# A change to a kernel

A Trainium2 kernel in raw Bass. Each change is traced through the code before it is run; then its result is given, and at the end why.

## The kernel

This version passes the check below.

~~~python
from contextlib import ExitStack
import concourse.bass as bass
from concourse import mybir
F32 = mybir.dt.float32
F32R = mybir.dt.float32r
I32 = mybir.dt.int32
ALU = mybir.AluOpType
ACT = mybir.ActivationFunctionType
AX = mybir.AxisListType
P = 128
SLOTS = 32
ONEHOT = [10, 11, 16, 17, 18]
GROUPS = [[(0, 4)], [(4, 4)], [(12, 4)], [(19, 4)], [(23, 4)], [(8, 2)]]
def features(group):
    return [f + k for f, n in group for k in range(n)]
def plan_steps(T, NU, NOH, NG, ND):
    steps = []
    for n in range(NOH):
        steps.append(("hot", 0, n))
        if 1 <= n <= NG:
            steps.append(("group", 0, n - 1))
    steps += [("group", 0, g) for g in range(NOH - 1, NG)]
    later = [("hot", 1, n) for n in range(NOH)]
    for t in range(T):
        chains = [c for c in ((t - 1,) if t <= ND else ()) if c >= 0] + ([t] if t >= ND else [])
        groups = [("group", t + 1, g) for g in range(NG)] if t + 1 < T else []
        for u in range(NU):
            steps.append(("gram", t, u))
            if t == 0 and u == 1:
                steps.append(later.pop(0))
        for c in chains:
            steps += groups[:1] + [("l1", c)] + groups[1:2] + [("h1", c)] + groups[2:3] + [("l2", c)]
            groups = groups[3:]
        while groups or later:
            steps += [later.pop(0)] if later else []
            steps += groups[:1]
            groups = groups[1:]
    return steps
def dlrm_tower(nc, dense, ids, tables, w1, b1, w2, b2, w3, out):
    B, D = dense.shape
    NF = len(tables) + 1
    N1, N2 = w2.shape
    T = B // P
    HT = T // 2
    HB = HT * P
    NCOL = NF - 1
    NQ = (NCOL + 3) // 4
    GB = 4
    UG = 8
    UB = GB * UG
    NU = P // UB
    GC = GB * NCOL
    BK = 512
    NOH = len(ONEHOT)
    R8 = 8
    RP = tables[ONEHOT[0] - 1].shape[0] // R8
    NG = len(GROUPS)
    NPAIR = NF * (NF - 1) // 2
    ACT_ONLY = 1
    ND = 2
    ACT_CHUNKS = (2, 4, 7)
    OHB = 16
    RAW = 2
    gathered = [f for g in GROUPS for f in features(g) if f]
    assert D == P and N1 == BK and sorted(gathered + ONEHOT) == list(range(1, NF))
    assert all(tables[f - 1].shape[0] == R8 * RP for f in ONEHOT) and w1.shape[0] == 2 * D + NPAIR
    steps = plan_steps(T, NU, NOH, NG, ND)
    banked = [s for s in steps if s[0] in ("hot", "group", "h1")]
    def bank_of(s):
        return banked.index(s) % 2
    def stored_by_act(s):
        return s[0] != "group" or s[1] == 1 or s[2] % 2 == 1
    def stored_count(s):
        return sum(stored_by_act(b) == stored_by_act(s) for b in banked[:banked.index(s) + 1])
    def pair_row(i):
        return D + i * NF - i * (i + 1) // 2
    def pair_runs():
        for i in range(NCOL):
            n, j = pair_row(i) - D, i + 1
            while j < NF:
                k = min(NF - j, P - n % P)
                yield i, j, k, n // P, n % P
                n, j = n + k, j + k
    PACKS = len(list(pair_runs()))
    NK = NPAIR // P + 1
    KR = NPAIR - (NK - 1) * P
    assert 64 <= KR < 96
    def act_stores(t, q):
        return q >= (0, 2, 2, 2)[t]
    def act_builds(h, c):
        return h == 0 and c in ACT_CHUNKS
    def chunks_built(h, n, c, on_act):
        return sum(act_builds(a, k) == on_act
                   for a in range(h + 1) for m in range(NOH if a < h else n + 1)
                   for k in range(R8 if (a, m) != (h, n) else c + 1))
    def next_hot(s):
        m = s[1] * NOH + s[2] + 1
        return (m // NOH, m % NOH) if m < 2 * NOH else None
    def chunk_no(h, n, c):
        return (h * NOH + n) * R8 + c
    with ExitStack() as ctx:
        def sb(name, shape, dt=F32):
            return ctx.enter_context(nc.sbuf_tensor(name, shape, dt))
        def sem(name):
            return ctx.enter_context(nc.semaphore(name))
        ids_i = sb("ids_i", [P, T, NF - 1], I32)
        ids_f = sb("ids_f", [P, T, NF - 1])
        ids_t = sb("ids_t", [NF - 1, B], F32R)
        x_rows = sb("x_rows", [P, T, D])
        rows = sb("rows", [P, 2, len(gathered), D])
        emb_t = sb("emb_t", [P, T, P, SLOTS])
        z = sb("z", [P, 2, NQ, P])
        w_pair = sb("w_pair", [P, NQ, N1])
        zd = sb("zd", [P, 2, NK, P])
        w_d = sb("w_d", [P, NK, N1])
        w_x = sb("w_x", [P, N1])
        w_2 = sb("w_2", [P, N1 // P, N2])
        w_3 = sb("w_3", [P, N2])
        b_2 = sb("b_2", [1, N2])
        ones = sb("ones", [1, P])
        zeros = sb("zeros", [P, 1])
        ident = sb("ident", [P, P])
        ident_r = sb("ident_r", [NF - 1, NF - 1], F32R)
        row_i = sb("row_i", [P, R8], I32)
        row_no = sb("row_no", [P, R8])
        neg_row = sb("neg_row", [P, R8])
        tab = sb("tab", [P, RAW, R8, D])
        tab_hi = sb("tab_hi", [P, NOH, R8, D], F32R)
        tab_lo = sb("tab_lo", [P, NOH, R8, D], F32R)
        hot = sb("hot", [P, OHB, HB], F32R)
        away = sb("away", [P, 2, HB])
        h1 = sb("h1", [P, N1])
        w_xb = h1
        h1_t = sb("h1_t", [P, N1 // P, P])
        h2w = sb("h2w", [P, N2])
        y = sb("y", [P, T])
        ps = ctx.enter_context(nc.psum_tensor("ps", [P, 8, BK], F32))
        ROT, GRAM, H = 0, 2, 6
        IDV, IDA = (2, 6), 4
        ids_in = sem("ids_in")
        x_in = sem("x_in")
        tab_in = [sem(f"tab_in{n}") for n in range(NOH)]
        w_pair_in = sem("w_pair_in")
        w_d_in = sem("w_d_in")
        zd_in = [sem(f"zd_in{t}") for t in range(ND)]
        w_x_in = sem("w_x_in")
        w_2_in = sem("w_2_in")
        small_in = sem("small_in")
        rows_in = [[sem(f"rows_in{t}_{g}") for g in range(NG)] for t in range(T)]
        y_out = sem("y_out")
        zeros_ready = sem("zeros_ready")
        w_pair_zeroed = sem("w_pair_zeroed")
        ident_zeroed = sem("ident_zeroed")
        ident_ready = sem("ident_ready")
        row_i_ready = sem("row_i_ready")
        row_no_ready = sem("row_no_ready")
        pads_ready = sem("pads_ready")
        ids_f_ready = sem("ids_f_ready")
        ids_t_ps = sem("ids_t_ps")
        ids_t_ready = sem("ids_t_ready")
        w_x_ready = sem("w_x_ready")
        ids_bc_dve = sem("ids_bc_dve")
        ids_bc_act = sem("ids_bc_act")
        hi_ready = sem("hi_ready")
        lo_ready = sem("lo_ready")
        hot_dve = sem("hot_dve")
        away_ready = sem("away_ready")
        hot_act = sem("hot_act")
        hot_used = sem("hot_used")
        group_ps = sem("group_ps")
        stored_dve = sem("stored_dve")
        stored_act = sem("stored_act")
        gram_ps = sem("gram_ps")
        z_dve = sem("z_dve")
        z_act = sem("z_act")
        l1_ps = sem("l1_ps")
        h1_ready = sem("h1_ready")
        h1_t_ps = sem("h1_t_ps")
        l2_ps = sem("l2_ps")
        h2w_ready = sem("h2w_ready")
        y_ready = sem("y_ready")
        def wait_stored(eng, s):
            eng.wait_ge(stored_act if stored_by_act(s) else stored_dve, stored_count(s))
        def wait_z(eng, units):
            eng.wait_ge(z_act, units)
            if units > ACT_ONLY * NU:
                eng.wait_ge(z_dve, units - ACT_ONLY * NU)
        def wait_z_free(eng, t):
            if t - 2 < ND:
                eng.wait_ge(zd_in[t - 2], 16 * PACKS)
            else:
                eng.wait_ge(l1_ps, t - 1)
        def z_copies(t, u):
            bank = GRAM + 2 * (u % 2)
            for q in range(GB):
                for r in range(4):
                    nq = len(range(r, NCOL, 4))
                    src = ps[32 * q:32 * q + SLOTS, bank:bank + 2, 0:4 * GC].rearrange(
                        "p k (g c) -> p k g c", g=4)[:, :, :, q * NCOL + r:(q + 1) * NCOL:4]
                    dst = z[32 * r:32 * r + SLOTS, t % 2, 0:nq, u * UB:(u + 1) * UB].rearrange(
                        "p n (k g b) -> p k g b n", k=2, b=GB)[:, :, :, q, :]
                    yield q, src, dst
        def group_copies(s):
            _, t, g = s
            m = 0
            for f0, n in GROUPS[g]:
                yield (emb_t[:, t, :, f0:f0 + n],
                       ps[:, ROT + bank_of(s), m * P:(m + n) * P].rearrange("p (f b) -> p b f", f=n))
                m += n
        block = ctx.enter_context(nc.Block())
        @block.sync
        def _(sp):
            sp.dma_start(ids_i[:], ids.rearrange("(t p) f -> p t f", p=P)).then_inc(ids_in, 16)
            for n, f in enumerate(ONEHOT):
                if n >= RAW:
                    sp.wait_ge(lo_ready, n - RAW + 1)
                sp.dma_start(tab[0:RP, n % RAW], tables[f - 1].rearrange("(p c) d -> p c d", c=R8)).then_inc(tab_in[n], 16)
            sp.dma_start(w_x[:], w1[0:D, :]).then_inc(w_x_in, 16)
            sp.dma_start(w_xb[:], w1[D + NPAIR:, :]).then_inc(w_x_in, 16)
            sp.dma_start(w_d[:, 0:NK - 1, :], w1[D:D + (NK - 1) * P, :].rearrange("(k p) n -> p k n", p=P)).then_inc(w_d_in, 16)
            sp.dma_start(w_d[0:KR, NK - 1, :], w1[D + (NK - 1) * P:D + NPAIR, :]).then_inc(w_d_in, 16)
            sp.dma_start(w_d[KR:KR + 1, NK - 1, :], b1.rearrange("(a n) -> a n", a=1)).then_inc(w_d_in, 16)
            sp.dma_start(w_2[:], w2.rearrange("(c p) n -> p c n", p=P)).then_inc(w_2_in, 16)
            sp.dma_start(b_2[:], b2.rearrange("(a n) -> a n", a=1)).then_inc(small_in, 16)
            sp.dma_start(w_3[:], w3.rearrange("n a -> a n").to_broadcast([P, N2])).then_inc(small_in, 16)
            sp.wait_ge(w_pair_zeroed, 1)
            for i in range(NCOL):
                at = 32 * (i % 4)
                sp.dma_start(w_pair[at + i + 1:at + NF, i // 4, :],
                             w1[pair_row(i):pair_row(i) + NF - 1 - i, :]).then_inc(w_pair_in, 16)
            at = 32 * (NCOL % 4)
            sp.dma_start(w_pair[at:at + 1, NQ - 1, :], b1.rearrange("(a n) -> a n", a=1)).then_inc(w_pair_in, 16)
            sp.wait_ge(pads_ready, 1)
            for t in range(ND):
                wait_z(sp, (t + 1) * NU)
                for i, j, n, k, p in pair_runs():
                    at = 32 * (i % 4) + j
                    sp.dma_start(zd[p:p + n, t % 2, k, :], z[at:at + n, t % 2, i // 4, :]).then_inc(zd_in[t], 16)
            for t in range(T):
                sp.wait_ge(y_ready, t + 1)
                sp.dma_start(out[t * P:(t + 1) * P, :], y[:, t:t + 1]).then_inc(y_out, 16)
            sp.wait_ge(y_out, 16 * T)
        @block.gpsimd
        def _(pool):
            nc.gpsimd.memset(ident[:], 0.0).then_inc(ident_zeroed, 1)
            nc.gpsimd.iota(row_i[:], pattern=[[1, R8]], base=0, channel_multiplier=R8).then_inc(row_i_ready, 1)
            pool.wait_ge(ident_zeroed, 1)
            nc.gpsimd.affine_select(out=ident[:], in_=ident[:], compare_op=ALU.not_equal, fill=1.0, base=0,
                                    pattern=[[-1, P]], channel_multiplier=1).then_inc(ident_ready, 1)
            pool.wait_ge(ids_in, 16)
            for t in range(T):
                if t >= 2:
                    pool.wait_ge(group_ps, (t - 1) * NG)
                for g, group in enumerate(GROUPS):
                    for f in features(group):
                        if f:
                            pool.indirect_dma_start(
                                out=rows[:, t % 2, gathered.index(f), :], out_offset=None, in_=tables[f - 1],
                                in_offset=bass.IndirectOffsetOnAxis(ids_i[:, t, f - 1:f], 0),
                            ).then_inc(rows_in[t][g], 16)
        @block.scalar
        def _(act):
            act.dma_start(x_rows[:], dense.rearrange("(t p) d -> p t d", p=P)).then_inc(x_in, 16)
            act.wait_ge(zeros_ready, 1)
            nc.scalar.copy(w_pair[:].rearrange("p k n -> p (k n)"),
                           zeros[:].to_broadcast([P, NQ * N1])).then_inc(w_pair_zeroed, 1)
            def split_hi(n):
                act.wait_ge(tab_in[n], 16)
                nc.scalar.copy(tab_hi[0:RP, n], tab[0:RP, n % RAW]).then_inc(hi_ready, 1)
            def build_hots(h, n):
                act.wait_ge(ids_bc_act, n + 1)
                def one_hot(c):
                    a = chunks_built(h, n, c, True)
                    act.wait_ge(away_ready, a)
                    k = chunk_no(h, n, c)
                    if k >= OHB:
                        act.wait_ge(hot_used, k - OHB + 1)
                    nc.scalar.activation(hot[0:RP, k % OHB], away[0:RP, a % 2], ACT.Relu, bias=1.0,
                                         scale=-1.0).then_inc(hot_act, 1)
                for m, c in enumerate(ACT_CHUNKS):
                    a = chunks_built(h, n, c, True)
                    if a == 1:
                        act.wait_ge(row_no_ready, 1)
                    if a > 2:
                        act.wait_ge(hot_act, a - 2)
                    nc.scalar.activation(away[0:RP, a % 2], ps[0:RP, IDA + n % 2, 0:HB], ACT.Abs,
                                         bias=neg_row[0:RP, c:c + 1]).then_inc(away_ready, 1)
                    if m:
                        one_hot(ACT_CHUNKS[m - 1])
                one_hot(ACT_CHUNKS[-1])
            def store_hot(s):
                _, h, n = s
                act.wait_ge(hot_used, chunk_no(h, n, R8 - 1) + 1)
                nc.scalar.copy(emb_t[:, h * HT:(h + 1) * HT, :, ONEHOT[n]],
                               ps[:, ROT + bank_of(s), 0:HB].rearrange("p (t b) -> p t b", t=HT)).then_inc(stored_act, 1)
            split_hi(0)
            build_hots(0, 0)
            split_hi(1)
            for s in steps:
                if s[0] == "hot":
                    ahead = next_hot(s)
                    if ahead and ahead[0] == 0:
                        build_hots(*ahead)
                        if ahead[1] + 1 < NOH:
                            split_hi(ahead[1] + 1)
                    store_hot(s)
                if s[0] == "group" and stored_by_act(s):
                    act.wait_ge(group_ps, s[1] * NG + s[2] + 1)
                    copies = list(group_copies(s))
                    for dst, src in copies[:-1]:
                        nc.scalar.copy(dst, src)
                    nc.scalar.copy(*copies[-1]).then_inc(stored_act, 1)
                elif s[0] == "gram":
                    _, t, u = s
                    act.wait_ge(gram_ps, t * NU + u + 1)
                    if u == 0 and t >= 2:
                        wait_z_free(act, t)
                    last = None
                    for q, src, dst in z_copies(t, u):
                        if act_stores(t, q):
                            last = nc.scalar.copy(dst, src)
                    last.then_inc(z_act, 1)
                elif s[0] == "l1":
                    t = s[1]
                    act.wait_ge(l1_ps, t + 1)
                    if t >= 1:
                        act.wait_ge(h1_t_ps, t)
                    nc.scalar.activation(h1[:], ps[:, H, :], ACT.Relu).then_inc(h1_ready, 1)
                elif s[0] == "h1":
                    t = s[1]
                    act.wait_ge(h1_t_ps, t + 1)
                    if t >= 1:
                        act.wait_ge(l2_ps, t)
                    nc.scalar.copy(h1_t[:], ps[:, ROT + bank_of(s), :].rearrange(
                        "p (c b) -> p c b", b=P)).then_inc(stored_act, 1)
        @block.vector
        def _(dve):
            nc.vector.memset(zeros[:], 0.0).then_inc(zeros_ready, 1)
            nc.vector.memset(ones[:], 1.0)
            nc.vector.memset(emb_t[:, 0:HT, :, NF:], 0.0)
            dve.wait_ge(ids_in, 16)
            nc.vector.tensor_copy(ids_f[:], ids_i[:]).then_inc(ids_f_ready, 1)
            dve.wait_ge(ident_ready, 1)
            nc.vector.tensor_copy(ident_r[:], ident[0:NF - 1, 0:NF - 1])
            dve.wait_ge(row_i_ready, 1)
            nc.vector.tensor_scalar(neg_row[:], row_i[:], -1.0, None, ALU.mult)
            nc.vector.tensor_copy(row_no[:], row_i[:]).then_inc(row_no_ready, 1)
            dve.wait_ge(ids_t_ps, 1)
            nc.vector.tensor_copy(ids_t[:], ps[0:NF - 1, IDV[1], :]).then_inc(ids_t_ready, 1)
            dve.wait_ge(row_no_ready, 1)
            def build_hots(h, n):
                dve.wait_ge(ids_bc_dve, h * NOH + n + 1)
                for c in range(R8):
                    if h == 0 and c == 3:
                        dve.wait_ge(hi_ready, n + 1)
                        nc.vector.tensor_tensor(tab_lo[0:RP, n], tab[0:RP, n % RAW], tab_hi[0:RP, n].bitcast(F32),
                                                ALU.subtract).then_inc(lo_ready, 1)
                    if not act_builds(h, c):
                        k = chunk_no(h, n, c)
                        if k >= OHB:
                            dve.wait_ge(hot_used, k - OHB + 1)
                        nc.vector.tensor_scalar(hot[0:RP, k % OHB], ps[0:RP, IDV[h] + n % 2, 0:HB], row_no[0:RP, c:c + 1],
                                                None, ALU.is_equal).then_inc(hot_dve, 1)
            build_hots(0, 0)
            nc.vector.memset(emb_t[:, HT:, :, NF:], 0.0)
            at = 32 * (NCOL % 4)
            nc.vector.memset(z[at:at + 1, :, NQ - 1, :], 1.0)
            nc.vector.memset(zd[64:KR + 1, :, NK - 1, :], 1.0).then_inc(pads_ready, 1)
            for s in steps:
                if s[0] == "hot":
                    if next_hot(s):
                        build_hots(*next_hot(s))
                elif s[0] == "group" and not stored_by_act(s):
                    dve.wait_ge(group_ps, s[1] * NG + s[2] + 1)
                    copies = list(group_copies(s))
                    for dst, src in copies[:-1]:
                        nc.vector.tensor_copy(dst, src)
                    nc.vector.tensor_copy(*copies[-1]).then_inc(stored_dve, 1)
                elif s[0] == "gram":
                    _, t, u = s
                    if (t, u) == (0, 0):
                        dve.wait_ge(w_x_in, 32)
                        nc.vector.tensor_tensor(w_x[:], w_x[:], w_xb[:], ALU.add).then_inc(w_x_ready, 1)
                    if t < ACT_ONLY:
                        continue
                    dve.wait_ge(gram_ps, t * NU + u + 1)
                    if u == 0 and t >= 2:
                        wait_z_free(dve, t)
                    mine = [(dst, src) for q, src, dst in z_copies(t, u) if not act_stores(t, q)]
                    for dst, src in mine[:-1]:
                        nc.vector.tensor_copy(dst, src)
                    nc.vector.tensor_copy(*mine[-1]).then_inc(z_dve, 1)
                elif s[0] == "l2":
                    t = s[1]
                    dve.wait_ge(l2_ps, t + 1)
                    if t == 0:
                        dve.wait_ge(small_in, 32)
                    if t >= 1:
                        dve.wait_ge(y_ready, t)
                    nc.vector.scalar_tensor_tensor(out=h2w[:], in0=ps[:, H, 0:N2], scalar=0.0, in1=w_3[:],
                                                   op0=ALU.max, op1=ALU.mult).then_inc(h2w_ready, 1)
                    dve.wait_ge(h2w_ready, t + 1)
                    nc.vector.tensor_reduce(out=y[:, t:t + 1], in_=h2w[:], axis=AX.X, op=ALU.add).then_inc(y_ready, 1)
        @block.tensor
        def _(pe):
            pe.wait_ge(ids_f_ready, 1)
            pe.wait_ge(ident_ready, 1)
            for t in range(T):
                last = nc.tensor.transpose(ps[0:NF - 1, IDV[1], t * P:(t + 1) * P], ids_f[:, t], ident[:])
            last.then_inc(ids_t_ps, 1)
            def broadcast_ids(h, n):
                f = ONEHOT[n] - 1
                picks = ident_r[:, f:f + 1].to_broadcast([NF - 1, P])
                if n >= 2:
                    pe.wait_ge(hot_dve, chunks_built(h, n - 2, R8 - 1, False))
                    if h == 0:
                        pe.wait_ge(hot_act, chunks_built(0, n - 2, R8 - 1, True))
                cols = ids_t[:, h * HB:(h + 1) * HB]
                nc.tensor.matmul(ps[:, IDV[h] + n % 2, 0:HB], picks, cols, start=True, stop=True).then_inc(ids_bc_dve, 1)
                if h == 0:
                    nc.tensor.matmul(ps[:, IDA + n % 2, 0:HB], picks, cols, start=True, stop=True).then_inc(ids_bc_act, 1)
            def wait_bank(s):
                k = banked.index(s)
                if k >= 2:
                    wait_stored(pe, banked[k - 2])
            pe.wait_ge(ids_t_ready, 1)
            broadcast_ids(0, 0)
            broadcast_ids(0, 1)
            for s in steps:
                if s[0] == "hot":
                    _, h, n = s
                    wait_bank(s)
                    if h == 0:
                        pe.wait_ge(hi_ready, n + 1)
                    bank = ps[:, ROT + bank_of(s), 0:HB]
                    for c in range(R8):
                        on_act = act_builds(h, c)
                        pe.wait_ge(hot_act if on_act else hot_dve, chunks_built(h, n, c, on_act))
                        one_hot = hot[0:RP, chunk_no(h, n, c) % OHB]
                        nc.tensor.matmul(bank, tab_hi[0:RP, n, c], one_hot, start=c == 0, stop=False)
                        if h == 0 and c == 0:
                            pe.wait_ge(lo_ready, n + 1)
                        nc.tensor.matmul(bank, tab_lo[0:RP, n, c], one_hot,
                                         start=False, stop=c == R8 - 1).then_inc(hot_used, 1)
                    if h * NOH + n + 2 < 2 * NOH:
                        broadcast_ids((h * NOH + n + 2) // NOH, (h * NOH + n + 2) % NOH)
                elif s[0] == "group":
                    _, t, g = s
                    feats = features(GROUPS[g])
                    if 0 in feats:
                        pe.wait_ge(x_in, 16)
                    pe.wait_ge(rows_in[t][g], 16 * (len(feats) - (0 in feats)))
                    wait_bank(s)
                    for m, f in enumerate(feats):
                        src = rows[:, t % 2, gathered.index(f), :] if f else x_rows[:, t]
                        last = nc.tensor.transpose(ps[:, ROT + bank_of(s), m * P:(m + 1) * P], src, ident[:])
                    last.then_inc(group_ps, 1)
                elif s[0] == "gram":
                    _, t, u = s
                    if u == 0:
                        if t == 0:
                            pe.wait_ge(pads_ready, 1)
                        for b in [("group", t, g) for g in range(NG)] + [("hot", t // HT, NOH - 1)]:
                            wait_stored(pe, b)
                        if t == 0:
                            pe.wait_ge(hot_dve, chunks_built(0, NOH - 1, R8 - 1, False))
                            pe.wait_ge(hot_act, chunks_built(0, NOH - 1, R8 - 1, True))
                    k = t * NU + u
                    if k >= 2:
                        wait_z(pe, k - 1)
                    for g in range(UG):
                        b0 = u * UB + g * GB
                        last = nc.tensor.matmul(ps[:, GRAM + 2 * (u % 2) + g // 4, g % 4 * GC:(g % 4 + 1) * GC],
                                                emb_t[:, t, b0:b0 + GB, :].rearrange("p b f -> p (b f)"),
                                                emb_t[:, t, b0:b0 + GB, 0:NCOL], start=True, stop=True)
                    last.then_inc(gram_ps, 1)
                elif s[0] == "l1":
                    t = s[1]
                    if t == 0:
                        pe.wait_ge(hot_dve, chunks_built(1, NOH - 1, R8 - 1, False))
                        pe.wait_ge(w_x_ready, 1)
                        pe.wait_ge(w_d_in, 48)
                    else:
                        pe.wait_ge(h2w_ready, t)
                    nc.tensor.matmul(ps[:, H, :], emb_t[:, t, :, 0], w_x[:], start=True, stop=False)
                    if t < ND:
                        pe.wait_ge(zd_in[t], 16 * PACKS)
                        for k in range(NK):
                            used = P if k < NK - 1 else KR + 1
                            last = nc.tensor.matmul(ps[:, H, :], zd[0:used, t % 2, k, :], w_d[0:used, k, :],
                                                    start=False, stop=k == NK - 1)
                    else:
                        if t == ND:
                            pe.wait_ge(w_pair_in, 16 * (NCOL + 1))
                        wait_z(pe, (t + 1) * NU)
                        for k in range(NQ):
                            used = P if k < NQ - 1 else 32 * (NCOL % 4) + 1
                            last = nc.tensor.matmul(ps[:, H, :], z[0:used, t % 2, k, :], w_pair[0:used, k, :],
                                                    start=False, stop=k == NQ - 1)
                    last.then_inc(l1_ps, 1)
                elif s[0] == "h1":
                    t = s[1]
                    pe.wait_ge(h1_ready, t + 1)
                    wait_bank(s)
                    for c in range(N1 // P):
                        last = nc.tensor.transpose(ps[:, ROT + bank_of(s), c * P:(c + 1) * P],
                                                   h1[:, c * P:(c + 1) * P], ident[:])
                    last.then_inc(h1_t_ps, 1)
                elif s[0] == "l2":
                    t = s[1]
                    wait_stored(pe, ("h1", t))
                    if t == 0:
                        pe.wait_ge(w_2_in, 16)
                        pe.wait_ge(small_in, 32)
                    for c in range(N1 // P):
                        nc.tensor.matmul(ps[:, H, 0:N2], h1_t[:, c], w_2[:, c], start=c == 0, stop=False)
                    nc.tensor.matmul(ps[:, H, 0:N2], ones[0:1, :], b_2[0:1, :],
                                     start=False, stop=True).then_inc(l2_ps, 1)
def kernel(**inputs):
    import numpy as _np
    import concourse.bacc as _bacc
    from concourse import mybir as _mybir
    from concourse.bass_utils import run_bass_kernel_spmd as _run
    nc = _bacc.Bacc("TRN2", target_bir_lowering=False, num_devices=1)
    arrays, aps = {}, {}
    tables = [f"tbl_{n}" for n in range(26)]
    for name in ["r_dense_features", "ids", *tables, "W_top1", "b_top1", "W_top2", "b_top2", "W_top3"]:
        a = _np.ascontiguousarray(inputs[name])
        arrays[f"in_{name}_dram"] = a
        aps[name] = nc.dram_tensor(f"in_{name}_dram", a.shape, _mybir.dt.from_np(a.dtype), kind="ExternalInput").ap()
    out = nc.dram_tensor("out_dram", (inputs["r_dense_features"].shape[0], 1), F32, kind="ExternalOutput").ap()
    dlrm_tower(nc, aps["r_dense_features"], aps["ids"], [aps[n] for n in tables], aps["W_top1"], aps["b_top1"],
               aps["W_top2"], aps["b_top2"], aps["W_top3"], out)
    r = _run(nc, [arrays], core_ids=[0])
    return r.results[0]["out_dram"]
~~~

## The check

Each version is built for the chip and then run in the instruction-level simulator with its race detector on. The run must end, and the outputs must be finite and agree with the reference within bounds. A version can fail by a data race, a semaphore race, a deadlock, NaN or inf, wrong values, a read of memory that it has not written, or a refusal by the build. The simulator fills memory that was never written with NaN and refuses most reads of bytes that still belong to an earlier tile.

## Change 1, to the kernel above

~~~diff
--- before.py
+++ after.py
@@ -22,15 +22,15 @@
     steps += [("group", 0, g) for g in range(NOH - 1, NG)]
     later = [("hot", 1, n) for n in range(NOH)]
     for t in range(T):
-        chains = [c for c in ((t - 1,) if t <= ND else ()) if c >= 0] + ([t] if t >= ND else [])
+        tops = [c for c in ((t - 1,) if t <= ND else ()) if c >= 0] + ([t] if t >= ND else [])
         groups = [("group", t + 1, g) for g in range(NG)] if t + 1 < T else []
         for u in range(NU):
             steps.append(("gram", t, u))
             if t == 0 and u == 1:
                 steps.append(later.pop(0))
-        for c in chains:
-            steps += groups[:1] + [("l1", c)] + groups[1:2] + [("h1", c)] + groups[2:3] + [("l2", c)]
-            groups = groups[3:]
+        for c in tops:
+            steps += groups[:1] + [("top", c)] + groups[1:2]
+            groups = groups[2:]
         while groups or later:
             steps += [later.pop(0)] if later else []
             steps += groups[:1]
@@ -65,7 +65,7 @@
     assert D == P and N1 == BK and sorted(gathered + ONEHOT) == list(range(1, NF))
     assert all(tables[f - 1].shape[0] == R8 * RP for f in ONEHOT) and w1.shape[0] == 2 * D + NPAIR
     steps = plan_steps(T, NU, NOH, NG, ND)
-    banked = [s for s in steps if s[0] in ("hot", "group", "h1")]
+    banked = [s for s in steps if s[0] in ("hot", "group")]
     def bank_of(s):
         return banked.index(s) % 2
     def stored_by_act(s):
@@ -81,6 +81,7 @@
                 k = min(NF - j, P - n % P)
                 yield i, j, k, n // P, n % P
                 n, j = n + k, j + k
+    NB = N1 // P
     PACKS = len(list(pair_runs()))
     NK = NPAIR // P + 1
     KR = NPAIR - (NK - 1) * P
@@ -129,9 +130,8 @@
         tab_lo = sb("tab_lo", [P, NOH, R8, D], F32R)
         hot = sb("hot", [P, OHB, HB], F32R)
         away = sb("away", [P, 2, HB])
-        h1 = sb("h1", [P, N1])
-        w_xb = h1
-        h1_t = sb("h1_t", [P, N1 // P, P])
+        w_xb = sb("w_xb", [P, N1])
+        h1_t = sb("h1_t", [P, 2, NB, P])
         h2w = sb("h2w", [P, N2])
         y = sb("y", [P, T])
         ps = ctx.enter_context(nc.psum_tensor("ps", [P, 8, BK], F32))
@@ -175,7 +175,6 @@
         z_act = sem("z_act")
         l1_ps = sem("l1_ps")
         h1_ready = sem("h1_ready")
-        h1_t_ps = sem("h1_t_ps")
         l2_ps = sem("l2_ps")
         h2w_ready = sem("h2w_ready")
         y_ready = sem("y_ready")
@@ -189,7 +188,7 @@
             if t - 2 < ND:
                 eng.wait_ge(zd_in[t - 2], 16 * PACKS)
             else:
-                eng.wait_ge(l1_ps, t - 1)
+                eng.wait_ge(l1_ps, (t - 1) * NB)
         def z_copies(t, u):
             bank = GRAM + 2 * (u % 2)
             for q in range(GB):
@@ -200,6 +199,8 @@
                     dst = z[32 * r:32 * r + SLOTS, t % 2, 0:nq, u * UB:(u + 1) * UB].rearrange(
                         "p n (k g b) -> p k g b n", k=2, b=GB)[:, :, :, q, :]
                     yield q, src, dst
+        def block_ps(c):
+            return ps[:, H + c % 2, c // 2 * P:(c // 2 + 1) * P]
         def group_copies(s):
             _, t, g = s
             m = 0
@@ -320,19 +321,13 @@
                         if act_stores(t, q):
                             last = nc.scalar.copy(dst, src)
                     last.then_inc(z_act, 1)
-                elif s[0] == "l1":
+                elif s[0] == "top":
                     t = s[1]
-                    act.wait_ge(l1_ps, t + 1)
-                    if t >= 1:
-                        act.wait_ge(h1_t_ps, t)
-                    nc.scalar.activation(h1[:], ps[:, H, :], ACT.Relu).then_inc(h1_ready, 1)
-                elif s[0] == "h1":
-                    t = s[1]
-                    act.wait_ge(h1_t_ps, t + 1)
-                    if t >= 1:
-                        act.wait_ge(l2_ps, t)
-                    nc.scalar.copy(h1_t[:], ps[:, ROT + bank_of(s), :].rearrange(
-                        "p (c b) -> p c b", b=P)).then_inc(stored_act, 1)
+                    if t >= 2:
+                        act.wait_ge(l2_ps, t - 1)
+                    for c in range(NB):
+                        act.wait_ge(l1_ps, t * NB + c + 1)
+                        nc.scalar.activation(h1_t[:, t % 2, c], block_ps(c), ACT.Relu).then_inc(h1_ready, 1)
         @block.vector
         def _(dve):
             nc.vector.memset(zeros[:], 0.0).then_inc(zeros_ready, 1)
@@ -390,14 +385,14 @@
                     for dst, src in mine[:-1]:
                         nc.vector.tensor_copy(dst, src)
                     nc.vector.tensor_copy(*mine[-1]).then_inc(z_dve, 1)
-                elif s[0] == "l2":
+                elif s[0] == "top":
                     t = s[1]
                     dve.wait_ge(l2_ps, t + 1)
                     if t == 0:
                         dve.wait_ge(small_in, 32)
                     if t >= 1:
                         dve.wait_ge(y_ready, t)
-                    nc.vector.scalar_tensor_tensor(out=h2w[:], in0=ps[:, H, 0:N2], scalar=0.0, in1=w_3[:],
+                    nc.vector.scalar_tensor_tensor(out=h2w[:], in0=ps[:, H, BK - N2:], scalar=0.0, in1=w_3[:],
                                                    op0=ALU.max, op1=ALU.mult).then_inc(h2w_ready, 1)
                     dve.wait_ge(h2w_ready, t + 1)
                     nc.vector.tensor_reduce(out=y[:, t:t + 1], in_=h2w[:], axis=AX.X, op=ALU.add).then_inc(y_ready, 1)
@@ -474,7 +469,7 @@
                                                 emb_t[:, t, b0:b0 + GB, :].rearrange("p b f -> p (b f)"),
                                                 emb_t[:, t, b0:b0 + GB, 0:NCOL], start=True, stop=True)
                     last.then_inc(gram_ps, 1)
-                elif s[0] == "l1":
+                elif s[0] == "top":
                     t = s[1]
                     if t == 0:
                         pe.wait_ge(hot_dve, chunks_built(1, NOH - 1, R8 - 1, False))
@@ -482,40 +477,34 @@
                         pe.wait_ge(w_d_in, 48)
                     else:
                         pe.wait_ge(h2w_ready, t)
-                    nc.tensor.matmul(ps[:, H, :], emb_t[:, t, :, 0], w_x[:], start=True, stop=False)
                     if t < ND:
-                        pe.wait_ge(zd_in[t], 16 * PACKS)
-                        for k in range(NK):
-                            used = P if k < NK - 1 else KR + 1
-                            last = nc.tensor.matmul(ps[:, H, :], zd[0:used, t % 2, k, :], w_d[0:used, k, :],
-                                                    start=False, stop=k == NK - 1)
+                        pairs = [(zd, w_d, k, P if k < NK - 1 else KR + 1) for k in range(NK)]
                     else:
-                        if t == ND:
-                            pe.wait_ge(w_pair_in, 16 * (NCOL + 1))
-                        wait_z(pe, (t + 1) * NU)
-                        for k in range(NQ):
-                            used = P if k < NQ - 1 else 32 * (NCOL % 4) + 1
-                            last = nc.tensor.matmul(ps[:, H, :], z[0:used, t % 2, k, :], w_pair[0:used, k, :],
-                                                    start=False, stop=k == NQ - 1)
-                    last.then_inc(l1_ps, 1)
-                elif s[0] == "h1":
-                    t = s[1]
-                    pe.wait_ge(h1_ready, t + 1)
-                    wait_bank(s)
-                    for c in range(N1 // P):
-                        last = nc.tensor.transpose(ps[:, ROT + bank_of(s), c * P:(c + 1) * P],
-                                                   h1[:, c * P:(c + 1) * P], ident[:])
-                    last.then_inc(h1_t_ps, 1)
-                elif s[0] == "l2":
-                    t = s[1]
-                    wait_stored(pe, ("h1", t))
+                        pairs = [(z, w_pair, k, P if k < NQ - 1 else 32 * (NCOL % 4) + 1) for k in range(NQ)]
+                    for c in range(NB):
+                        cols = slice(c * P, (c + 1) * P)
+                        if t * NB + c >= 2:
+                            pe.wait_ge(h1_ready, t * NB + c - 1)
+                        nc.tensor.matmul(block_ps(c), w_x[:, cols], emb_t[:, t, :, 0], start=True, stop=False)
+                        if c == 0 and t < ND:
+                            pe.wait_ge(zd_in[t], 16 * PACKS)
+                        elif c == 0:
+                            if t == ND:
+                                pe.wait_ge(w_pair_in, 16 * (NCOL + 1))
+                            wait_z(pe, (t + 1) * NU)
+                        for values, weights, k, used in pairs:
+                            last = nc.tensor.matmul(block_ps(c), weights[0:used, k, cols], values[0:used, t % 2, k, :],
+                                                    start=False, stop=k == len(pairs) - 1)
+                        last.then_inc(l1_ps, 1)
                     if t == 0:
                         pe.wait_ge(w_2_in, 16)
                         pe.wait_ge(small_in, 32)
-                    for c in range(N1 // P):
-                        nc.tensor.matmul(ps[:, H, 0:N2], h1_t[:, c], w_2[:, c], start=c == 0, stop=False)
-                    nc.tensor.matmul(ps[:, H, 0:N2], ones[0:1, :], b_2[0:1, :],
-                                     start=False, stop=True).then_inc(l2_ps, 1)
+                    sums = ps[:, H, BK - N2:]
+                    nc.tensor.matmul(sums, ones[0:1, :], b_2[0:1, :], start=True, stop=False)
+                    for c in range(NB):
+                        pe.wait_ge(h1_ready, t * NB + c + 1)
+                        last = nc.tensor.matmul(sums, h1_t[:, t % 2, c], w_2[:, c], start=False, stop=c == NB - 1)
+                    last.then_inc(l2_ps, 1)
 def kernel(**inputs):
     import numpy as _np
     import concourse.bacc as _bacc
~~~

### Trace

1. The hunks, in order:
- `plan_steps`: `l1`/`h1`/`l2` become one `("top", c)`. Two groups are taken per chain instead of three.
- `banked` loses `h1`, which changes the rotation over banks 0 and 1 and the counts of `stored_act`.
- `NB = N1 // P` is new.
- SBUF: `h1` goes, `w_xb` gets its own bytes, and `h1_t` gets two slots.
- Semaphore `h1_t_ps` goes. `wait_z_free` scales its `l1_ps` count by `NB`.
- `block_ps(c)` is new and covers banks 6 and 7.
- ScalarE: four Relu activations per tile, from PSUM into `h1_t`.
- VectorE: its input moves to `ps[:, H, BK - N2:]`.
- TensorE: four transposed first-layer groups, then the bias matmul first and four second-layer matmuls.

2. Sizes. There are 26 tables, so NF=27, NCOL=26, NQ=7, NPAIR=351, NK=3 and KR=95. `ids_t` is filled from one bank and `act_stores` has four entries, so T=4 and HB=256. N1=512, so NB=4. N2 is not printed; 256 is plausible, and `BK - N2` is then 256.

3. Does the plan keep every step once? Chains: t=0 has none, t=1 has [0], t=2 has [1, 2], t=3 has [3]. Six groups exist for t+1. At t=1 two are consumed around top 0, and the while loop emits four. At t=2 four are consumed and two remain. At t=3 `groups` is empty and slices give nothing. All five `later` hots are emitted by the end of t=0. The plan is complete.

4. Rotation and counts. `bank_of`, `stored_count` and `wait_bank` all derive from the same `banked`, and ScalarE's remaining increments of `stored_act` come from hots and groups only. No remaining line looks up `("h1", t)` or waits on `h1_t_ps`. These agree.

5. Space, in bytes per partition with N2=256. The large items are emb_t 65536, rows 21504, tab_hi and tab_lo 40960, hot 16384, w_pair 14336, tab 8192, z 7168, w_d 6144, w_2 4096 and h1_t 4096. All items together come to about 206876. The limit is about 208 KiB, so about 6 KB are left. The change grows the total by 2048 only, and it fits at this N2.

6. Who writes `w_xb` before its read? SP's `dma_start(w_xb[:], ...)` increments `w_x_in`, and VectorE has `wait_ge(w_x_in, 32)`, the full sum of both DMAs. TensorE's first `w_x` use follows `w_x_ready`.

7. Is the math right? A block is `w_x[:, cols].T @ emb_t[:, t, :, 0]`: 128 hidden units by 128 batch rows. The pair parts contract `used` rows, 96 for k=2 of `w_d`, with the ones row at 95 against b1. The result is already transposed, so `h1_t[:, t % 2, c]` is a proper stationary operand for `w_2[:, c]`. Shapes agree and all moving widths are at most 512. Values are right if ordered.

8. Bank 7 is newly used by the top. Earlier users are the h=1 id broadcasts, `IDV[1] + n % 2`, in banks 6 and 7. Top 0 waits on `hot_dve` for all chunks through (1, 4), so VectorE has finished reading both. Closed for both banks.

9. Accumulation bits. Blocks 0 and 2 share bank 6, and blocks 1 and 3 share bank 7. A `start=True` clears the bits of the whole bank, as the Trainium skill's PSUM page says, but block 0's group has ended before block 2 starts, since matmuls complete in order. The bias matmul likewise starts after block 2 ended. No group is open at a clear.

10. ScalarE's reads against TensorE's writes in the c loop. The wait is `h1_ready >= 4t + c - 1` when 4t + c ≥ 2.
- t=0, c=2: waits 1, so block 0 in bank 6 has been read.
- c=3: waits 2, so block 1 in bank 7 has been read.
- t=1, c=0: waits 3, so tile 0's block 2 (bank 6) has been read, and `h2w_ready >= 1` covers the sums in bank 6.
- t=1, c=1: waits 4, so tile 0's block 3 has been read.
- t=3, c=3: waits 14, so tile 3's block 1 has been read.

Each write into a bank follows the last read of that bank. The waits guard whole banks, not columns.

11. Does the second layer's first write have the same guard? After c=3 comes `sums = ps[:, H, BK - N2:]` and `matmul(sums, ones[0:1, :], b_2[0:1, :], start=True, ...)`, in bank 6, all partitions. The last `h1_ready` wait before it is c=3's, 4t+2: at t=0 the value 2, blocks 0 and 1 only. Block 2 sits in bank 6, columns 128:256, and its reader is ScalarE's third activation, which starts after `l1_ps >= 4t+3` and increments `h1_ready` to 4t+3. TensorE waits for that value only at c=2 of the loop after the bias matmul. At t=0 the waits on `w_2_in` and `small_in` say nothing about ScalarE; at t=1..3 there is no wait at all.

12. Can another path order them? Block 3's matmuls lie between in bank 7, but they give time and no dependency. `wait_z`, `zd_in` and `h2w_ready` come before block 0. So ScalarE's read of block 2 and TensorE's bias write are unordered, on the same bank and all four quadrants. The loop's c=0 and c=1 sum matmuls wait 4t+1 and 4t+2, which also do not cover block 2. With N2=256 the columns are disjoint (128:256 against 256:512), so no value is overwritten. The Trainium skill's PSUM page nevertheless says that a different address in the same bank and quadrant collides, with wrong data read and an error, and that guarding goes by bank × quadrant.

13. Sums against block 3's read: bank 7 against bank 6, no conflict. VectorE's read of sums waits `l2_ps >= t+1`, and the next TensorE write to bank 6 waits `h2w_ready`.

14. `h1_t` slots. Tile 2 writes slot 0 after `l2_ps >= 1`, so tile 0's reads are done; tile 3 waits 2. `z` reuse: t=2 and 3 take the `zd_in` branch, and the scaled `l1_ps` branch never runs.

15. Deadlock. In top t, TensorE waits for ScalarE's Relus, which wait for blocks already issued and for `l2_ps >= t-1` of an earlier tile. VectorE then waits `l2_ps`. The group before a top is issued by TensorE first. No cycle forms.

16. Weighing. Dataflow, shapes, slots and progress hold. The one gap is the bias matmul writing bank 6 while ScalarE may be reading block 2 there, first met at top 0 and repeated every tile. It exists on any schedule as a missing order, though block 3's work often hides the overlap in time and the bytes are disjoint. The forecast is a reported PSUM bank conflict; the alternative is a pass, if only overlapping bytes or actual simultaneous access count.

Verdict before the run: it fails with a data race (chance of passing: 35 in 100).

### Result

The version failed with a data race.

~~~text
PsumBankConflict: PSUM bank conflict (core 0): Activation READ(ps) and the earlier PE WRITE(ps) both use PSUM bank 6, partitions 0-31, and nothing orders them: the earlier instruction is PE instruction #310 and engine Activation is only synchronized with PE instructions through #303.
Prior Instruction I-1572 :  PE Matmult wait:S[h1_ready]>=2 out=[dt.float32@ps_set+3328:[[4096, 128], [1, 256]]] in=[dt.float32@w_2_set+256:[[1024, 128], [1, 256]], dt.float32@h1_t_set+128:[[1024, 128], [1, 128]]] start_tensor_calc=False stop_tensor_calc=False tile_size=(128, 128) tile_position=(0, 0) 
Current Instruction I-664 : ACT Activation wait:S[l1_ps]>=3 out=[dt.float32@h1_t_set+256:[[1024, 128], [1, 128]]] in=[dt.float32@ps_set+3200:[[4096, 128], [1, 128]], 0, 1, 0] func=ActivationFunctionType.Relu  update:S[h1_ready]++1
~~~

## Trying a fix

Step 11 found this. Activation's read is block 2 at `ps_set+3200`, waiting `l1_ps` 3; PE #310 is the second-layer matmul at `ps_set+3328`, waiting only `h1_ready` 2. The repair needs `t * NB + NB - 1` before the bias matmul, the first `sums` write, so that every write is covered.

~~~diff
--- before.py
+++ after.py
@@ -501,4 +501,5 @@
                         pe.wait_ge(small_in, 32)
                     sums = ps[:, H, BK - N2:]
+                    pe.wait_ge(h1_ready, t * NB + NB - 1)
                     nc.tensor.matmul(sums, ones[0:1, :], b_2[0:1, :], start=True, stop=False)
                     for c in range(NB):
~~~

With `h1_ready` at 4t+3, blocks 0 and 2 in bank 6 have been read before any `sums` write; block 3's read is in bank 7. Block 2's `l1_ps` increment is already issued ahead of the wait, so no cycle forms, and space is unchanged. VectorE's later read is ordered behind ScalarE's through `l2_ps`. The remaining risk is a second fault hidden by the first, perhaps in the changed rotation of banks 0 and 1, but the recount found none. Chance of passing: 91 in 100.

The patched version passed the check.

The pass confirms that the added wait removes the reported conflict and brings neither a deadlock nor a second fault in the simulator; the patched version was not run on a chip. It cures the fault: ScalarE's read of block 2 is ordered before the bias matmul. Given up is the chance that the bias matmul and the first two sum matmuls overlap that read. The sum loop's waits at c=0 and c=1 ask for smaller counts and its wait at c=2 for the same count, so all three are now redundant. No other printed place needs the mend.

## Why change 1 failed

The deciding rule is in the message and on the Trainium skill's PSUM page: accesses of two engines must be kept apart by bank × quadrant, not by address, so disjoint columns do not help. The page says that such an overlap raises `PSUM_COLLISION` and that colliding reads mostly return wrong data, so the result on a chip can be wrong whenever the two overlap in time. In the original kernel, `pe.wait_ge(h1_ready, t + 1)` and `wait_stored(pe, ("h1", t))` stood between the Relu and layer two.

The trace in hindsight. The forecast of a failure was right, and steps 11 and 12 decided it. Step 12 already covered the c=0 and c=1 sum matmuls, and the message names the latter. Step 16 is too narrow in "The one gap is the bias matmul": three writes, bias, c=0 and c=1, lack the order. Step 12 is also wrong that `wait_z` and `zd_in` come before block 0: the code waits on them inside block 0, after its `w_x` matmul. They still precede block 2 and so do not order its read. The total of 206876 bytes holds on a recount. Step 2's guess that N2 is 256 is confirmed by `[1, 256]` in the message. The doubt whether disjoint columns count is settled for the checker: they do.

To carry over. When a change puts a later layer's sums into a PSUM bank that another engine still drains, check that the first write, not only a later matmul of the loop, is ordered after the other engine's last read of that bank in the quadrants it writes, disjoint columns included.
